# Macaron block: MoE feed-forward, windowed attention, MoE feed-forward again

A Trainium2 kernel in raw Bass, and a series of changes to it. Each change is traced through the code, then its result is given.

Four groups of 2048 rows pass through a top-2 mixture of eight experts, a windowed 16-head attention and a second mixture, in seven parts: one per group in the first pass, then groups (0, 1), 2 and 3. For each group, routing on DVE, ACT and PE picks experts and slots, Pool scatters the normalised rows into `x_sorted`, and SP loads them tile by tile. PE runs `up` into the `h_banks` and `down` into the `y_banks`, ACT applies GELU between them, and DVE scales the results. Each engine's queue is fixed by `take_turns`, which advances generators by the letters of an order string and then drains them. Semaphore counts order the engines, and the eight PSUM banks are shared between routing, attention and experts by stage.

## The inputs

The reference program's inputs, by name, type and shape:

~~~text
L0_attn_x: float32 [32, 256, 128]
L0_attn_Wq: float32 [128, 128]
L0_attn_Wk: float32 [128, 128]
L0_attn_Wv: float32 [128, 128]
L0_attn_Wo: float32 [128, 128]
L0_ffn_Wg: float32 [128, 8]
L0_ffn_bg: float32 [8]
L0_ffn_W1: float32 [8, 128, 512]
L0_ffn_b1: float32 [8, 512]
L0_ffn_W2: float32 [8, 512, 128]
L0_ffn_b2: float32 [8, 128]
~~~

## The kernel

This version passes the check below. Parts that the changes do not touch are left out, as marked.

~~~python
from contextlib import ExitStack
import concourse.bass as bass
from concourse import mybir
F32 = mybir.dt.float32
F16 = mybir.dt.float16
BF16 = mybir.dt.bfloat16
I32 = mybir.dt.int32
U32 = mybir.dt.uint32
ALU = mybir.AluOpType
ACT = mybir.ActivationFunctionType
X = mybir.AxisListType.X
P = 128
D = 128
E = 8
H = 512
HC = H // P
HEADS = 16
DK = D // HEADS
RADIUS = 8
W = RADIUS + 1
HALO = 4
SCORE_SCALE = 1.0 / (2.0 * 0.28)
LN_EPS = 1e-5
WS = 64.0
LOW = -1e30
J = 16
C = 4
JC = J // C
CH = 8
JH = J // CH
KV = J + RADIUS
SLOT_TILE = 256
SPARE = 10
TAIL = P
ROW = 288
Q = 4
JQ = J // Q
IDS = 8
Y_LAG = 2
H_RING = 6
DMA = 16
SPLITS = (((0,), (1,), (2,), (3,)), ((0, 1), (2,), (3,)))
LOADS = 4
SUMMED_BY_DVE = (1, 3, 5, 7)
BURST = 4
B2_LO = 32
ROOT_START = 1597463007.0
PE_ORDER = (
    "rrrrrrrrrrrrrrrrrrerrrrrrrrreeeeeeeeeeeeeeeeeeeeeeeeeeeeeeeeeeeeeerreeeeeeeerrrrrrreeeeeeeeeeeeeeeeeeeeeeeeeee"
    "reeeeeeeeeeeeeeeeeeeeeeeeeeeeeeeeeeeeeeeeeeeeeeeeeeeeeeeepepeeeepepeeeepeeepepeeepeeeepeepeepeepeeepepepaaaaaa"
    "pepepaapepeeeeeeeeeeeeeeeaaaeeeeeeeeeeeeeeeeeeeaeeeeeeeeeeeeeeeeeeeeeeaeaaeepepaapappeepepeaapaaeaaapepaaeaape"
    "aaapepaapaapepaapeaapreaaaaerprpeereeeeeereereereaeereereaeeeeeaeereeaeeeeeeeeeeeeeeeeeaeeeeeaeeeeaappapapepep"
    "epepaaaapapapappaapaapaaapaapaapppaaaaaaraaeeeereeeeeeeerereeeereeereeeeaaeeaeereeareeeeereeaeeereaaaaaaaaaaaa"
    "aapaappaaapppaappaapppppppppaaaepapraaaeeaeeeeepeeereeeeeeereeeeeeerererererereeeeeeereeaaaeeaeeeeeeeeeeeeeeea"
    "eeeeeeeeaeeeaeaaaeeeeeeaaeaaeaaaeeeaaeaaeaaaeeeeeaaeaaeeeeeeeeerererrerereererereeeeeereeeeeeeeeeeeeeeeeeeeeee"
    "eeeeeeeeeeeeeeeeeeeeeeeeeeeeeeeeeeeeeeeeeeeeeeeeeeeeeeeeeeeeeeeeeeeeeeeeeeeeeeeeeeeeeeeeeeeeeeeeeeeeeeeeeeeeee"
    "eeeeeeeeeeeeeeeeeeeeeeeeeeeeeeeeeeeeeeeeeeeeeeeeeeeeeeeeeeeeeeeeeeeeeeeeeeeee"
)
DVE_ORDER = (
    "rrrrrrrhrrrhrrhhrrrrrrrrrrrhhrrrrrrrhhrhrhrrrhhrrrrrrrererreeeehhhheerrrrherererrrerrereeeeerrrrerererrerhhhee"
# ... lines 61 to 66 left out
ACT_ORDER = (
# ... lines 68 to 74 left out
POOL_ORDER = (
# ... lines 76 to 79 left out
SP_ORDER = (
# ... lines 81 to 83 left out
)
def take_turns(order, **streams):
    for name in order:
        next(streams[name], None)
    for stream in streams.values():
        for _ in stream:
            pass
class Steps:
    def __init__(self, eng, sem):
        self.eng, self.sem, self.n = eng, sem, 0
    def did(self, ins):
        ins.then_inc(self.sem, 1)
        self.n += 1
    def settle(self):
        if self.n:
            self.eng.wait_ge(self.sem, self.n)
class Tile:
    def __init__(self, p, at, n_wide, first_of_part, first_in_map):
        self.p, self.at = p, at
        self.halves = 2 if at < n_wide[p] else 1
        self.slots, self.per = self.halves * P, HC // self.halves
        self.in_map = first_in_map[p] + at
        self.n = first_of_part[p] + at
        self.u = 0
        self.ring, self.par = self.n % 4, self.n % 2
        self.begins_late = self.n > 0 and at == 0
        self.stage = 0 if p == 0 else 2 if p == len(n_wide) - 1 else 1
class Banks:
    def __init__(self, *rings):
        self.rings, self.uses, self.turns, self.last = rings, [], [0] * len(rings), {}
    def use(self, stage):
        ring = self.rings[stage]
        bank = ring[self.turns[stage] % len(ring)]
        self.turns[stage] += 1
        n = len(self.uses)
        self.uses.append((bank, self.last.get(bank, 0)))
        self.last[bank] = n + 1
def macaron(nc, x, Wq, Wk, Wv, Wo, Wg, bg, W1, b1, W2, b2, out):
    B, S, _ = x.shape
    N = B * S
    G = N // (P * J)
    PARTS = [gs for parts in SPLITS for gs in parts]
    PASS = [f for f, parts in enumerate(SPLITS) for _ in parts]
    NP = len(PARTS)
    GROUP = P * J
    TILES = G * J
    UNITS = [(2 * GROUP * len(gs) - E) // P + E for gs in PARTS]
    WIDE = [(n - E) // 2 for n in UNITS]
    HT = [n - w for n, w in zip(UNITS, WIDE)]
    FIRST = [sum(HT[:p]) for p in range(NP)]
    IN_MAP = [sum(-(-n // LOADS) * LOADS for n in HT[:p]) for p in range(NP)]
    MAP = IN_MAP[-1] + -(-HT[-1] // LOADS) * LOADS
    NT = sum(HT)
    HT_MAX = max(HT)
    REGION = [GROUP * len(gs) + TAIL for gs in PARTS]
    SLOTS = [E * n + SPARE * P for n in REGION]
    PART_OF = [[p for p in range(NP) if PASS[p] == f and g in PARTS[p]][0] for f in range(2) for g in range(G)]
    LOW_SEQ = S // J
    ALL_TILES = [Tile(p, at, WIDE, FIRST, IN_MAP) for p in range(NP) for at in range(HT[p])]
# ... lines 143 to 145 left out
    def y_moves(place, n):
        return DMA * sum(t.halves for t in ALL_TILES[:n] if t.n % IDS == place)
    x_sorted = [nc.dram_tensor(f"x_sorted{p}", [SLOTS[p], ROW // 2], F32, kind="Internal").ap() for p in range(NP)]
    y_pairs = nc.dram_tensor("y_pairs", [2 * N, D], F32, kind="Internal").ap()
# ... lines 150 to 152 left out
    with ExitStack() as ctx:
        def sb(name, shape, dt):
            return ctx.enter_context(nc.sbuf_tensor(name, shape, dt))
        def sem(name):
            return ctx.enter_context(nc.semaphore(name))
        def sems(name, n):
            return [sem(f"{name}{i}") for i in range(n)]
        x_sb = sb("x_sb", [P, TILES * D], F32)
        BLOCKS = E * HC
# ... lines 162 to 221 left out
        tile_row = sb("tile_row", [1, MAP], I32)
        row_ends = sb("row_ends", [1, NP * E], I32)
        no_rows = sb("no_rows", [P, 1, ROW // 2], F32)
        xn_at = ([xn_r[:]] + [prod[:, i].rearrange("p j w d -> p (j w) d")[:, 0:J] for i in range(2)]
                 + [xn_r[:]] * (G + 1))
        XN_LAST = 3
        w_stage = qkv[:].rearrange("p s c -> p (s c)")[:, 0:BLOCKS * P].rearrange("p (n d) -> p n d", d=P)
        y_last = qkv[:].rearrange("p s c -> p (s c)")[:, 0:len(PARTS[-1]) * J * 2 * D].rearrange(
            "p (g j k d) -> p g j k d", g=len(PARTS[-1]), j=J, k=2)
        qk_stage = qkv[:].rearrange("p s c -> p (s c)")[:, BLOCKS * P:BLOCKS * P + 2 * D]
        b2_stage = score[:].rearrange("p j w h -> p (j w h)")[:, 0:E * D]
        b2_again = score[:].rearrange("p j w h -> p (j w h)")[:, E * D:2 * E * D].bitcast(F16)[:, 0:E * D]
        b1_rows = score[:].rearrange("p j w h -> p (j w h)")[0:E * HC, 2 * E * D:2 * E * D + P]
        class PlanScratch:
            def __init__(self, p):
                e1, n = E + 1, HT[p]
                flat, rest = xnT_r[0:1].rearrange("o k j n -> o (k j n)"), onehot[0:1].rearrange("o j k e -> o (j k e)")
                self.sums = flat[:, 0:2 * e1 * E].rearrange("o (k e f) -> o k e f", k=2, e=e1)
                self.begun = flat[:, 0:e1 * n].rearrange("o (e n) -> o e n", n=n)
                self.unit, self.expert, self.expert2, self.row, self.row2 = (rest[:, k * n:(k + 1) * n] for k in range(5))
        bank = [ctx.enter_context(nc.psum_tensor(f"bank{i}", [P, 512], F32)) for i in range(8)]
        h_banks, y_banks = Banks((0, 1, 2), (0, 1), (0, 1, 2, 6)), Banks((3, 7), (3,), (3, 7))
        for t in ALL_TILES:
            for b in range(t.halves):
                h_banks.use(t.stage)
            y_banks.use(t.stage)
        prep_bank = [bank[2], bank[4]]
        PREPS = len(prep_bank)
        def y_bank(t):
            return bank[y_banks.uses[t.n][0]][:, 0:t.halves * D].rearrange("p (i d) -> p i d", i=t.halves)
        def slots_of(t):
            return xsT[:, t.ring, 0:2 * t.slots].rearrange("p (s n) -> p s n", s=2)
        def h_part(t, b):
            return h_f[:, (t.u + b) % H_RING].rearrange("p (c n) -> p c n", n=t.slots)
        turn_bank = bank[5][:, 0:2 * P]
        def logit_bank(q):
            return bank[6][:, 0:J * E] if q < G else bank[5][:, 2 * P:2 * P + J * E]
        def rank_bank(q):
            return bank[6][:, J * E:(2 * J + 1) * E] if q < G else bank[5][:, 0:(J + 1) * E]
        score_bank = bank[6:8]
        consts_loaded = sem("consts_loaded")
        w_loaded = sem("w_loaded")
        w2_loaded = sem("w2_loaded")
        w_rounded = sem("w_rounded")
        w_split = sem("w_split")
        x_loaded = sem("x_loaded")
        x_begun = sem("x_begun")
# ... lines 269 to 278 left out
        quads_turned = sem("quads_turned")
        quads_ready = sem("quads_ready")
        gate_diff = sem("gate_diff")
        gate_exped = sem("gate_exped")
# ... lines 283 to 321 left out
        N_CONSTS = 9
        POOL_STEPS = 21 + NP
        SCATTERS = J * DMA
        def sums_before(g, c):
            return g * (CH - len(SUMMED_BY_DVE)) + sum(k not in SUMMED_BY_DVE for k in range(c))
        def xt(t, n=1):
            return x_sb[:, t * D:(t + n) * D]
        def carry_waits(eng):
            eng.sem_inc(waits_carried)
        PAIRS = J // 2
        QUADS = J // 4
        class Norm:
            def __init__(self, kind):
                self.stats = sb(f"stats_{kind}", [P, PAIRS, 6], F32)
                self.var = sb(f"var_{kind}", [P, J], F32)
                self.bits = sb(f"bits_{kind}", [P, J], I32)
                self.square = sb(f"square_{kind}", [P, J], F32)
                self.rstd = sb(f"rstd_{kind}", [P, J], F32)
                self.shift = sb(f"shift_{kind}", [P, J], F32)
                self.ready = sem(f"norm_ready_{kind}")
                self.xn_ready = sem(f"xn_ready_{kind}")
        norm_r, norm_p = Norm("r"), Norm("p")
        def experts_of(engine, t):
            n = min(LOADS, HT[t.p] - t.at)
            return nc.values_load_multi_w_load_instructions(
                tile_expert[0:1, t.in_map:t.in_map + n], engines=[engine], min_val=0, max_val=E - 1,
                skip_runtime_bounds_check_because="the plan sums at most E - 1 marks of 0 or 1 to each")[1]
        block = ctx.enter_context(nc.Block())
        @block.sync
        def _(sp):
# ... lines 352 to 359 left out
            for g in range(1, G):
                sp.wait_ge(x_loaded, g * DMA)
                sp.dma_start(x_sb[:, g * J * D:(g + 1) * J * D], x_v[g]).then_inc(x_loaded, DMA)
                if g == 1:
                    sp.dma_start(w_stage.rearrange("p (e c) d -> p e (c d)", e=E),
                                 W1.rearrange("e d h -> d e h")).then_inc(w_loaded, DMA)
                    sp.dma_start(w2_sb[:].rearrange("p (e c) d -> p e c d", e=E),
                                 W2.rearrange("e (c p) d -> p e c d", p=P)).then_inc(w2_loaded, DMA)
            def clear_tails(p):
                sp.wait_ge(ends_ready, p + 1)
                for e in range(E):
                    at = p * E + e
                    row = sp.value_load(row_ends[0:1, at:at + 1], min_val=0, max_val=SLOTS[p] - TAIL)
                    sp.dma_start(x_sorted[p][bass.ds(row, TAIL), :].rearrange("(p i) c -> p i c", p=P),
                                 no_rows[:].to_broadcast([P, TAIL // P, ROW // 2])).then_inc(tails_cleared[p], DMA)
            def rows_sorted(p):
                sp.wait_ge(tails_cleared[p], (1 + E) * DMA)
                sp.wait_ge(plan_ready, p + 1)
                for r in range(2):
                    sp.wait_ge(rows_scattered[r], (PASS[p] * G + PARTS[p][-1] + 1) * SCATTERS)
            def load_x(t):
                row = sp.value_load(tile_row[0:1, t.in_map:t.in_map + 1], min_val=0, max_val=SLOTS[t.p] - t.slots)
                if t.n >= 4:
                    sp.wait_ge(h_done, ALL_TILES[t.n - 3].u)
                sp.dma_start_transpose(out=slots_of(t), in_=x_sorted[t.p].bitcast(F16)[bass.ds(row, t.slots), 0:2 * D]
                                       ).then_inc(xsT_loaded[t.ring], DMA)
                if t.n >= IDS:
                    sp.wait_ge(y_scattered[t.n % IDS], y_moves(t.n % IDS, t.n - IDS + 1))
                sp.dma_start(tile_ids[:, t.n % IDS, 0:t.halves],
                             x_sorted[t.p][bass.ds(row, t.slots), D:D + 2].rearrange("(i p) c -> p i c", i=t.halves)
                             ).then_inc(ids_loaded[t.n % IDS], DMA)
            def clear_spare(p):
                sp.dma_start(x_sorted[p][E * REGION[p]:, :].rearrange("(p n) c -> p n c", p=P),
                             no_rows[:].to_broadcast([P, SPARE, ROW // 2])).then_inc(tails_cleared[p], DMA)
            sp.wait_ge(pool_step, POOL_STEPS)
            clear_spare(0)
            def tiles():
                for t in ALL_TILES:
                    if t.at == 0:
                        clear_tails(t.p)
                        rows_sorted(t.p)
                    load_x(t)
                    if t.at == LOADS and t.p + 1 < NP:
                        clear_spare(t.p + 1)
                    yield
            def load_y(f, g):
                p = PART_OF[f * G + g]
                if g == PARTS[p][0]:
                    for s in range(IDS):
                        sp.wait_ge(y_scattered[s], y_moves(s, FIRST[p] + HT[p]))
                for c in range(C):
                    use = (f * G + g) * C + c
                    if use >= 2:
                        sp.wait_ge(combined, use - 1)
                    sp.dma_start(y_in[:, c % 2 * JC:(c % 2 + 1) * JC].rearrange("p j k d -> p (j k d)"),
                                 y_v[g][:, c * (2 * JC * D):(c + 1) * (2 * JC * D)]).then_inc(y_loaded[c], DMA)
                    yield
            def load_last(g):
                at = PARTS[-1].index(g)
                if at == 0:
                    for s in range(IDS):
                        sp.wait_ge(y_scattered[s], y_moves(s, NT))
                    sp.wait_ge(attn_added, G * CH)
                for c in range(C):
                    sp.dma_start(y_last[:, at, c * JC:(c + 1) * JC].rearrange("p j k d -> p (j k d)"),
                                 y_v[g][:, c * (2 * JC * D):(c + 1) * (2 * JC * D)]).then_inc(y_last_loaded[at * C + c], DMA)
                    yield
            def results():
                for g in range(G):
                    yield from load_y(0, g)
                for p in range(len(SPLITS[0]), NP - 1):
                    for g in PARTS[p]:
                        yield from load_y(1, g)
                        sp.wait_ge(combined, (G + g + 1) * C)
                        sp.dma_start(out_v[g], xt(g * J, J)).then_inc(out_stored, DMA)
                        yield
                for g in PARTS[-1]:
                    yield from load_last(g)
                for g in PARTS[-1]:
                    for c in range(C):
                        sp.wait_ge(combined, (G + g) * C + c + 1)
                        sp.dma_start(out_v[g][:, c * JC * D:(c + 1) * JC * D], xt(g * J + c * JC, JC)).then_inc(out_stored, DMA)
                        yield
            take_turns(SP_ORDER, t=tiles(), y=results())
            sp.wait_ge(out_stored, (G + len(PARTS[-1]) * (C - 1)) * DMA)
        @block.gpsimd
        def _(pool):
            pool.memset(no_rows[:], 0.0).then_inc(pool_step, 1)
            pool.memset(hl[:], 0.0).then_inc(pool_step, 1)
            pool.memset(ident[:], 0.0).then_inc(pool_step, 1)
            pool.memset(before16[:], 1.0).then_inc(pool_step, 1)
            pool.memset(window_mask[:], 0.0).then_inc(pool_step, 1)
            pool.memset(earlier[:], 1.0).then_inc(pool_step, 1)
            pool.memset(b2_hl[:], 0.0).then_inc(pool_step, 1)
            pool.memset(ones_b2[:], 1.0 / WS).then_inc(pool_step, 1)
            pool.iota(row_ids[:].rearrange("p (g r) -> p g r", g=G), [[2 * GROUP, G], [1, 2 * J]], base=0,
                      channel_multiplier=2 * J).then_inc(pool_step, 1)
            pool.wait_ge(pool_step, 9)
            pool.memset(no_rows[:].bitcast(I32)[:, :, D:D + 1], 2 * N).then_inc(pool_step, 1)
            pool.affine_select(out=ident[:], in_=ident[:], compare_op=ALU.not_equal, fill=1.0, base=0,
                               pattern=[[-1, P]], channel_multiplier=1).then_inc(pool_step, 1)
            pool.affine_select(out=before16[:], in_=before16[:], compare_op=ALU.is_gt, fill=0.0, base=0,
# ... lines 462 to 480 left out
            pool.memset(slot_base[:], 0.0).then_inc(pool_step, 1)
            pool.memset(xnT_p[:], 0.0).then_inc(pool_step, 1)
            pool.wait_ge(pool_step, POOL_STEPS)
            def scatter_rows(f, g):
                q, p = f * G + g, PART_OF[f * G + g]
                pool.wait_ge(slots_ready, q + 1)
                for c in range(Q):
                    pool.wait_ge(hl_ready, Q * q + c + 1)
                    carry_waits(pool)
                    for i in range(2 * JQ):
# ... lines 491 to 496 left out
                        pool.indirect_dma_start(
                            out=x_sorted[p],
                            out_offset=bass.IndirectOffsetOnAxis(ap=slots_all[:, at:at + 1], axis=0),
                            in_=hl[:, c % 2, i // 2, i % 2, :], in_offset=None).then_inc(rows_scattered[c % 2], DMA)
                        if f and (i + 1) % BURST == 0 and i + 1 < 2 * JQ:
                            yield
# ... lines 503 to 521 left out
        def _(act):
# ... lines 523 to 527 left out
            def prepare(g):
# ... lines 529 to 531 left out
                for i in range(PAIRS + 1):
# ... lines 533 to 537 left out
                    if i:
                        act.wait_ge(xn_p_turned, g * PAIRS + i)
                        if g and i == 1:
                            act.wait_ge(qkv_done, g * KV)
                        act.copy(xnT_p[:, 2 * i - 2:2 * i, HALO:HALO + P], prep_bank[(i - 1) % PREPS][:, 0:2 * P]
                                 .rearrange("p (j n) -> p j n", n=P)).then_inc(xnT_p_ready, 1)
                        yield
            def normalise_rows(q):
                act.wait_ge(norm_r.ready, q + 1)
                if q >= XN_LAST:
                    before = q - 1 if q > XN_LAST else 0
                    act.wait_ge(hl_ready, Q * (before + 1))
                    if before >= G:
                        act.wait_ge(xn_r_turned, PAIRS * (before - G + 1))
                    else:
                        act.wait_ge(quads_turned, QUADS * (before + 1))
                for i in range(PAIRS):
                    normalise(norm_r, xn_at[q][:, 2 * i:2 * i + 2, :], q % G * J + 2 * i, 2 * i)
                    yield
            def copy_turned(q):
                if q < G:
                    act.wait_ge(logits_made, q)
                    for i in range(QUADS):
                        act.wait_ge(quads_turned, q * QUADS + i + 1)
                        act.copy(xnT_p[:, 4 * i:4 * i + 4, HALO:HALO + P], bank[4 + i % 2][:].rearrange("p (j n) -> p j n", n=P)
                                 ).then_inc(quads_ready, 1)
                        yield
                    return
                for i in range(PAIRS):
                    n = (q - G) * PAIRS + i
                    act.wait_ge(xn_r_turned, n + 1)
                    act.copy(xnT_r[:, i % 2], turn_bank.rearrange("p (j n) -> p j n", n=P)).then_inc(xnT_r_ready, 1)
                    yield
            def highs():
                for q in range(2 * G):
                    for c in range(Q):
                        act.wait_ge(norm_r.xn_ready, q * PAIRS + (c + 1) * (PAIRS // Q))
                        if q or c >= 2:
                            act.wait_ge(rows_scattered[c % 2], q * SCATTERS + c // 2 * (2 * JQ * DMA))
                        act.copy(hl16[:, c % 2, :, :, 0:D], xn_at[q][:, c * JQ:(c + 1) * JQ, :].rearrange("p j (o d) -> p j o d", o=1)
                                 .to_broadcast([P, JQ, 2, D])).then_inc(hi_ready, 1)
                        yield
            def gate_exponentials(q):
                act.wait_ge(gate_diff, q + 1)
                act.activation(gate_exp[:], gate_exp[:], ACT.Exp).then_inc(gate_exped, 1)
                yield
            def copy_qkv(g):
                for k in range(KV):
                    act.wait_ge(qkv_done, g * KV + (k + 1))
                    if g:
                        act.wait_ge(pv_ready, (g - 1) * CH + min(k // 2, CH - 1) + 1)
                    lo = D if k < RADIUS else 0
                    act.copy(qkv[:, k, lo:3 * D], prep_bank[k % PREPS][:, lo:3 * D]).then_inc(qkv_ready, 1)
                    if (k + 1) % PREPS == 0:
                        yield
# ... lines 593 to 597 left out
            def copy_oT(g, c):
                act.wait_ge(o_turned, g * CH + (c + 1))
                act.copy(oT[:, c % 2], score_bank[c % 2][:, JH * D:2 * JH * D].rearrange("p (j n) -> p j n", n=P)
                         ).then_inc(oT_ready, 1)
                yield
            def attends():
                for g in range(G):
                    yield from exponentials(g, 0)
                    yield from exponentials(g, 1)
                    for c in range(CH):
                        yield from copy_oT(g, c)
            def round_weights():
                act.wait_ge(w_loaded, DMA)
                act.activation(w1_hl[:, :, 0, :], w_stage, ACT.Copy, scale=WS).then_inc(w_rounded, 1)
            def routes():
                act.wait_ge(b1_turned, 1)
                act.copy(b1_cols[:], bank[6][:, 0:E * HC]).then_inc(b1_ready, 1)
                yield
                yield from normalise_rows(0)
                act.wait_ge(pool_step, POOL_STEPS)
                act.wait_ge(consts_loaded, N_CONSTS * DMA)
                act.activation(b2_hl[0:1, :], b2_stage[0:1, :], ACT.Copy, scale=WS).then_inc(b2_rounded, 1)
                act.activation(b2_again[B2_LO:B2_LO + 1, :], b2_stage[B2_LO:B2_LO + 1, :], ACT.Copy,
                               scale=WS).then_inc(b2_rounded, 1)
                act.copy(wqkv[:, 0:2 * D].rearrange("p (m d h) -> p m h d", m=2, h=HEADS),
                         qk_stage.rearrange("p (m h d) -> p m h d", m=2, d=DK)).then_inc(qk_turned, 1)
                yield
                yield from gate_exponentials(0)
                round_weights()
                yield
                for q in range(2 * G):
                    if q + 1 < G:
                        yield from normalise_rows(q + 1)
                        yield from copy_turned(q + 1)
                    if q:
                        yield from gate_exponentials(q)
                    if G - 1 <= q < 2 * G - 1:
                        yield from normalise_rows(q + 1)
                        yield from copy_turned(q + 1)
            def prepares():
                for g in range(G):
                    yield from prepare(g)
                    yield from copy_qkv(g)
            def experts():
                for t in ALL_TILES:
                    if t.at == 0:
                        act.wait_ge(plan_ready, t.p + 1)
                    if t.at % LOADS == 0:
                        of_these = experts_of(mybir.EngineType.Activation, t)
                        yield
                    e = of_these[t.at % LOADS]
                    for b in range(t.halves):
                        u = t.u + b
                        act.wait_ge(h_done, u + 1)
                        if u >= H_RING:
                            act.wait_ge(y_done, tile_of_unit[u - H_RING] + 1)
                        for k in range(t.per):
                            ins = act.activation(h_part(t, b)[:, k, :], bank[h_banks.uses[u][0]][:, k * t.slots:(k + 1) * t.slots],
                                                 ACT.Gelu, bias=b1_cols[:, bass.ds(e * HC + (b * t.per + k), 1)], scale=1.0 / WS)
                        ins.then_inc(h_gelu, 1)
                        yield
            take_turns(ACT_ORDER, r=routes(), h=highs(), e=experts(), a=attends(), p=prepares())
        @block.tensor
        def _(pe):
            def prepare(g):
                for i in range(PAIRS):
                    n = g * PAIRS + i
                    pe.wait_ge(norm_p.xn_ready, n + 1)
                    if n >= PREPS:
                        pe.wait_ge(xnT_p_ready, n - PREPS + 1)
                    if g and i == 0:
                        pe.wait_ge(qkv_ready, g * KV)
                    for j in range(2):
                        ins = pe.transpose(prep_bank[i % PREPS][:, j * P:(j + 1) * P], xn_p[:, i % 2 * 2 + j, :], ident[:])
                    ins.then_inc(xn_p_turned, 1)
                    yield
            def turn_quad(q, i):
                n = q * QUADS + i
                pe.wait_ge(norm_r.xn_ready, 2 * n + 2)
                if n >= 2:
                    pe.wait_ge(quads_ready, n - 1)
                for j in range(4):
                    ins = pe.transpose(bank[4 + i % 2][:, j * P:(j + 1) * P], xn_at[q][:, 4 * i + j, :], ident[:])
                ins.then_inc(quads_turned, 1)
                yield
            def quad_logits(q, i):
                if q and i == 0:
                    pe.wait_ge(slots_ready, q)
                pe.wait_ge(quads_ready, q * QUADS + i + 1)
                for j in range(4 * i, 4 * i + 4):
                    ins = pe.matmul(logit_bank(q)[:, j * E:(j + 1) * E], xnT_p[:, j, HALO:HALO + P], wg_sb[:], start=True, stop=True)
                if i == QUADS - 1:
                    ins.then_inc(logits_made, 1)
                yield
            def make_logits(q):
# ... lines 693 to 719 left out
            def make_qkv(g):
# ... lines 721 to 723 left out
                for k in range(KV):
                    if k >= PREPS:
                        pe.wait_ge(qkv_ready, g * KV + (k - PREPS + 1))
                    if k < RADIUS:
                        pe.matmul(prep_bank[k % PREPS][:, D:3 * D], xnT_p[:, J - RADIUS + k, HALO - 1:HALO - 1 + P], wqkv[:, D:3 * D],
# ... lines 729 to 734 left out
            def attention(g):
# ... lines 736 to 747 left out
                def add_window(c):
                    pe.wait_ge(pv_ready, g * CH + (c + 1))
                    if c >= 2:
                        pe.wait_ge(attn_added, g * CH + (c - 1))
                    for w in range(W):
                        ins = pe.matmul(score_bank[c % 2][:, 0:JH * D].rearrange("p (j d) -> p j d", d=D), ident[:],
# ... lines 754 to 758 left out
                def turn_o(c):
                    pe.wait_ge(o_ready, g * CH + (c + 1))
                    if c in SUMMED_BY_DVE and c >= 2:
                        pe.wait_ge(attn_added, g * CH + (c - 1))
                    for j in range(JH):
                        ins = pe.transpose(score_bank[c % 2][:, (JH + j) * P:(JH + j + 1) * P], o_sb[:, c % 2, j, :], ident[:])
                    ins.then_inc(o_turned, 1)
                    yield
                def project(c):
                    pe.wait_ge(oT_ready, g * CH + (c + 1))
                    for j in range(JH):
                        ins = pe.matmul(score_bank[c % 2][:, j * D:(j + 1) * D], oT[:, c % 2, j, :], wo_sb[:],
# ... lines 771 to 783 left out
            def attends():
                for g in range(G):
                    yield from attention(g)
            def routes():
                pe.wait_ge(consts_loaded, N_CONSTS * DMA)
                pe.wait_ge(pool_step, POOL_STEPS)
                pe.transpose(bank[6][:, 0:E * HC], b1_rows, ident[0:E * HC, 0:E * HC]).then_inc(b1_turned, 1)
                pe.wait_ge(b1_ready, 1)
                yield
                yield from turn_quad(0, 0)
                for i in range(QUADS):
                    if i + 1 < QUADS:
                        yield from turn_quad(0, i + 1)
                    yield from quad_logits(0, i)
                for q in range(G):
                    for i in range(QUADS):
                        if q:
                            yield from quad_logits(q, i)
                    if q == 0:
                        yield from rank(0)
                    if q + 1 < G:
                        for i in range(QUADS):
                            yield from turn_quad(q + 1, i)
                    if q:
                        yield from rank(q)
                for q in range(G, 2 * G):
                    yield from make_logits(q)
                    yield from rank(q)
            def prepares():
                for g in range(G):
                    yield from prepare(g)
                    yield from make_qkv(g)
            w1_flat = w1_hl[:].rearrange("p n s d -> p (n s d)")
            w2_flat = w2_sb[:].rearrange("p n d -> p (n d)")
            def experts():
                def up(t, e):
                    pe.wait_ge(xsT_loaded[t.ring], (t.n // 4 + 1) * DMA)
                    for c in range(HC):
                        b, k = c // t.per, c % t.per
                        into, read = h_banks.uses[t.u + b]
                        if k == 0 and read:
                            pe.wait_ge(h_gelu, read)
                        dst = bank[into][:, k * t.slots:(k + 1) * t.slots]
                        for n, (ws, s) in enumerate(((0, 0), (0, 1), (1, 0))):
                            ins = pe.matmul(dst, w1_flat[:, bass.ds((e * HC + c) * (2 * P) + ws * P, P)],
                                            slots_of(t)[:, s], start=(n == 0), stop=(n == 2))
                        if k == t.per - 1:
                            ins.then_inc(h_done, 1)
                            yield
                def down(t, e):
                    into, read = y_bank(t), y_banks.uses[t.n][1]
                    if read:
                        pe.wait_ge(y_ready, read)
                    pe.matmul(into, ones_b2[:], b2_hl[:, bass.ds(e * D, D)].rearrange("k (o d) -> k o d", o=1)
                              .to_broadcast([P, t.halves, D]), start=True, stop=False)
                    for c in range(HC):
                        if c % t.per == 0:
                            pe.wait_ge(h_gelu, t.u + (c // t.per + 1))
                        for half in range(t.halves):
                            ins = pe.matmul(into[:, half, :], h_part(t, c // t.per)[:, c % t.per, half * P:(half + 1) * P],
                                            w2_flat[:, bass.ds((e * HC + c) * D, D)], start=False,
                                            stop=(c == HC - 1 and half == t.halves - 1))
                        if c == t.per - 1 < HC - 1:
                            yield
                    ins.then_inc(y_done, 1)
                    yield
                pe.wait_ge(w_split, 2)
                pe.wait_ge(w2_loaded, DMA)
                earlier_tile = None
                for t in ALL_TILES:
                    if t.begins_late:
                        yield from down(*earlier_tile)
                    if t.at == 0:
                        pe.wait_ge(plan_ready, t.p + 1)
                    if t.at % LOADS == 0:
                        of_these = experts_of(mybir.EngineType.PE, t)
                        yield
                    e = of_these[t.at % LOADS]
                    yield from up(t, e)
                    if earlier_tile and not t.begins_late:
                        yield from down(*earlier_tile)
                    earlier_tile = (t, e)
                yield from down(*earlier_tile)
            take_turns(PE_ORDER, r=routes(), e=experts(), a=attends(), p=prepares())
        @block.vector
        def _(dve):
            st, pt, at = Steps(dve, route_step), Steps(dve, prep_step), Steps(dve, attend_step)
            def statistics(norm, steps, n, t0, first_loads=False):
                def did(ins):
                    steps.did(ins)
                    steps.settle()
                if n:
                    dve.wait_ge(norm.xn_ready, n * PAIRS)
                carry_waits(dve)
                for i in range(PAIRS):
                    if first_loads and i == PAIRS // 2:
                        dve.wait_ge(x_loaded, DMA)
                    steps.did(dve.bn_stats(norm.stats[:, i, :], xt(t0 + 2 * i, 2).rearrange("p (a d) -> p d a", a=2)))
# ... lines 882 to 887 left out
                yield
                did(dve.tensor_scalar(norm.bits[:], var.bitcast(I32), 1, None, ALU.logical_shift_right))
                did(dve.tensor_scalar(y.bitcast(I32), norm.bits[:], -1.0, ROOT_START, ALU.mult, ALU.add))
                for _ in range(3):
# ... lines 892 to 897 left out
            def per_e(ap):
                return ap.rearrange("p (j e) -> p j e", e=E)
            def bc_e(ap):
                return ap.rearrange("p (j o) -> p j o", o=1).to_broadcast([P, J, E])
# ... lines 902 to 926 left out
            def route(f, g):
# ... lines 928 to 974 left out
                mine2 = gates[:, g * (J * 2):(g + 1) * (J * 2)].rearrange("p (j k) -> p j k", k=2)
                dve.tensor_scalar(mine2[:, :, 0], gate_inv[:], 0.5, None, ALU.mult).then_inc(gates_ready, 1)
                dve.scalar_tensor_tensor(out=mine2[:, :, 1], in0=gate_exp[:, :, E], scalar=0.5,
                                         in1=gate_inv[:], op0=ALU.mult, op1=ALU.mult).then_inc(gates_ready, 1)
                yield
            def combine(f, g, chunks=range(C)):
                for c in chunks:
# ... lines 982 to 989 left out
                    pt.settle()
                    dve.tensor_tensor(here, results[:, :, 1, :], here, ALU.add).then_inc(combined, 1)
                    yield
            def windows(lo, at, heads=False):
# ... lines 994 to 996 left out
            def attention(g):
                HJ = J // 2
                prod_of = (0, 1, 0, 1, 0, 1, 1, 0)
                def multiply_keys(c):
                    lo = c * JH
                    dve.wait_ge(qkv_ready, g * KV + (RADIUS + (c + 1) * JH))
                    if 2 <= c < 6:
                        dve.wait_ge(channels_added, g * C + (c - 1))
# ... lines 1005 to 1041 left out
                def prob_value(c):
# ... lines 1043 to 1046 left out
                    if c - 2 in SUMMED_BY_DVE:
                        dve.wait_ge(o_ready, g * CH + (c - 1))
                    at.settle()
                    dve.tensor_tensor(prod[:, c % 2].rearrange("p j w (h d) -> p j w h d", d=DK),
# ... lines 1051 to 1054 left out
                    if c in SUMMED_BY_DVE:
                        parts = prod[:, c % 2]
                        dve.wait_ge(pv_ready, g * CH + (c + 1))
                        for n in (4, 2):
                            at.did(dve.tensor_tensor(parts[:, :, 0:n], parts[:, :, 0:n], parts[:, :, n:2 * n], ALU.add))
# ... lines 1060 to 1089 left out
                def add_attention(c):
                    dve.wait_ge(attn_done, g * CH + (c + 1))
                    here = xt(g * J + c * JH, JH)
                    dve.tensor_tensor(here, score_bank[c % 2][:, 0:JH * D], here, ALU.add).then_inc(attn_added, 1)
                    yield
                if g == 0:
# ... lines 1096 to 1133 left out
            def attends():
                for g in range(G):
                    yield from attention(g)
# ... lines 1137 to 1141 left out
            def copy_first_quads():
                for i in range(QUADS):
                    dve.wait_ge(quads_turned, i + 1)
                    dve.tensor_copy(xnT_p[:, 4 * i:4 * i + 4, HALO:HALO + P], bank[4 + i % 2][:].rearrange("p (j n) -> p j n", n=P)
                                    ).then_inc(quads_ready, 1)
                    yield
            def planned(ins):
                st.did(ins)
                st.settle()
# ... lines 1151 to 1200 left out
            def routes():
                def normed(q):
                    if q == 0:
                        dve.wait_ge(x_begun, DMA)
                    elif q < G:
                        dve.wait_ge(x_loaded, (q + 1) * DMA)
                    else:
                        dve.wait_ge(attn_added, (q - G + 1) * CH)
                    yield from statistics(norm_r, st, q, q % G * J, first_loads=q == 0)
                yield from normed(0)
                yield from copy_first_quads()
                yield from route(0, 0)
                dve.wait_ge(pool_step, POOL_STEPS)
                st.did(dve.tensor_scalar(part_i[:], part_i[:], LOW_SEQ - 1, None, ALU.bitwise_and))
                st.settle()
                st.did(dve.tensor_scalar(seq_start[:], part_i[:], 0.0, None, ALU.is_equal))
                st.settle()
                st.did(dve.tensor_scalar(window_mask[:], window_mask[:], seq_start[:], None, ALU.mult))
                dve.wait_ge(consts_loaded, N_CONSTS * DMA)
                dve.wait_ge(b2_rounded, 2)
                lo = slice(B2_LO, B2_LO + 1)
                dve.scalar_tensor_tensor(out=b2_hl[lo, :], in0=b2_stage[lo, :], scalar=WS, in1=b2_again[lo, :],
                                         op0=ALU.mult, op1=ALU.subtract).then_inc(w_split, 1)
                yield
                for p, gs in enumerate(PARTS):
                    f = PASS[p]
                    for g in gs:
                        q = f * G + g
                        if q + 1 < G:
                            yield from normed(q + 1)
                        if q:
                            yield from route(f, g)
                        if g != gs[-1] and q >= G - 1:
                            yield from normed(q + 1)
                    yield from plan(p)
                    if p == 0:
                        yield from split_weights()
                    if G - 1 <= q < 2 * G - 1:
                        yield from normed(q + 1)
            def prepares():
                for g in range(G):
                    yield from combine(0, g)
                    dve.wait_ge(combined, (g + 1) * C)
                    yield from statistics(norm_p, pt, g, g * J)
                for g in range(G):
                    yield from combine(1, g)
            def experts():
                def take_y(t):
                    dve.wait_ge(y_done, t.n + 1)
                    if t.n >= IDS:
                        dve.wait_ge(y_scattered[t.n % IDS], y_moves(t.n % IDS, t.n))
                    dve.wait_ge(ids_loaded[t.n % IDS], (t.n // IDS + 1) * DMA)
                    dve.tensor_tensor(y_sb[:, t.n % IDS, 0:t.halves], y_bank(t), tile_ids[:, t.n % IDS, 0:t.halves, 1:2]
                                      .to_broadcast([P, t.halves, D]), ALU.mult).then_inc(y_ready, 1)
                for t in ALL_TILES:
                    take_y(t)
                    yield
            take_turns(DVE_ORDER, r=routes(), h=lows(), e=experts(), a=attends(), p=prepares())
_INS = ["L0_attn_x", "L0_attn_Wq", "L0_attn_Wk", "L0_attn_Wv", "L0_attn_Wo", "L0_ffn_Wg", "L0_ffn_bg",
        "L0_ffn_W1", "L0_ffn_b1", "L0_ffn_W2", "L0_ffn_b2"]
def kernel(**inputs):
# ... lines 1262 to 1267 left out
    for name in _INS:
        a = _np.ascontiguousarray(inputs[name])
        arrays[f"in_{name}"] = a
        args.append(nc.dram_tensor(f"in_{name}", a.shape, _mybir.dt.from_np(a.dtype), kind="ExternalInput").ap())
    args.append(nc.dram_tensor("out_0", arrays["in_L0_attn_x"].shape, F32, kind="ExternalOutput").ap())
# ... lines 1273 to 1276 left out
~~~

## The check

Each version is built for the chip and then run in the instruction-level simulator with its race detector on. The run must end, and the outputs must be finite and agree with the reference within bounds. A version can fail by a data race (a PSUM bank conflict among them), a semaphore race, a deadlock, NaN or inf, wrong values, a read of memory that it has not written, or a refusal by the build. The simulator fills memory that was never written with NaN and refuses most reads of bytes that still belong to an earlier tile.

## Change 1, to the kernel above

This one passes the check and is taken as given; later changes start from it.

~~~diff
--- before.py
+++ after.py
@@ -45,6 +45,9 @@
 BURST = 4
 B2_LO = 32
 ROOT_START = 1597463007.0
+EARLY_END = (1, 0)
+LATE_BEGIN = (4, 24)
+AHEAD = (1, 1, 1)
 PE_ORDER = (
     "rrrrrrrrrrrrrrrrrrerrrrrrrrreeeeeeeeeeeeeeeeeeeeeeeeeeeeeeeeeeeeeerreeeeeeeerrrrrrreeeeeeeeeeeeeeeeeeeeeeeeeee"
     "reeeeeeeeeeeeeeeeeeeeeeeeeeeeeeeeeeeeeeeeeeeeeeeeeeeeeeeepepeeeepepeeeepeeepepeeepeeeepeepeepeepeeepepepaaaaaa"
@@ -107,7 +110,8 @@
         self.u = 0
         self.ring, self.par = self.n % 4, self.n % 2
         self.begins_late = self.n > 0 and at == 0
-        self.stage = 0 if p == 0 else 2 if p == len(n_wide) - 1 else 1
+        self.stage = 0 if (p, at) < EARLY_END else 2 if (p, at) >= LATE_BEGIN else 1
+        self.ahead = AHEAD[self.stage]
 class Banks:
     def __init__(self, *rings):
         self.rings, self.uses, self.turns, self.last = rings, [], [0] * len(rings), {}
~~~

## Change 2, on top of change 1

~~~diff
--- before.py
+++ after.py
@@ -376,6 +376,8 @@
                     row = sp.value_load(row_ends[0:1, at:at + 1], min_val=0, max_val=SLOTS[p] - TAIL)
                     sp.dma_start(x_sorted[p][bass.ds(row, TAIL), :].rearrange("(p i) c -> p i c", p=P),
                                  no_rows[:].to_broadcast([P, TAIL // P, ROW // 2])).then_inc(tails_cleared[p], DMA)
+                    if e % 4 == 3:
+                        yield
             def rows_sorted(p):
                 sp.wait_ge(tails_cleared[p], (1 + E) * DMA)
                 sp.wait_ge(plan_ready, p + 1)
@@ -400,12 +402,14 @@
             def tiles():
                 for t in ALL_TILES:
                     if t.at == 0:
-                        clear_tails(t.p)
                         rows_sorted(t.p)
                     load_x(t)
                     if t.at == LOADS and t.p + 1 < NP:
                         clear_spare(t.p + 1)
                     yield
+            def tails():
+                for p in range(NP):
+                    yield from clear_tails(p)
             def load_y(f, g):
                 p = PART_OF[f * G + g]
                 if g == PARTS[p][0]:
@@ -444,7 +448,7 @@
                         sp.wait_ge(combined, (G + g) * C + c + 1)
                         sp.dma_start(out_v[g][:, c * JC * D:(c + 1) * JC * D], xt(g * J + c * JC, JC)).then_inc(out_stored, DMA)
                         yield
-            take_turns(SP_ORDER, t=tiles(), y=results())
+            take_turns(SP_ORDER, t=tiles(), c=tails(), y=results())
             sp.wait_ge(out_stored, (G + len(PARTS[-1]) * (C - 1)) * DMA)
         @block.gpsimd
         def _(pool):
~~~

The change makes `clear_tails` a generator and moves its calls from `tiles()` into a new stream `c=tails()` passed to `take_turns` with `SP_ORDER`. Two things are to be checked: whether the SP queue issues all the DMAs of `clear_tails(p)` ahead of the `tails_cleared[p]` wait in `rows_sorted(p)`, and whether each `ends_ready` wait can be met without work that SP issues after it.

`clear_tails(0)` holds eight DMAs, each adding `DMA` = 16 to `tails_cleared[0]`. `clear_spare(0)`, issued before `take_turns`, adds another 16. `rows_sorted(0)` waits for `(1 + E) * DMA` = 144. `take_turns` looks up each letter with `streams[name]`. The version it starts from passes only `t` and `y`, so a letter `c` would be a missing key there, and the diff leaves `SP_ORDER` alone. `c` therefore advances only in the closing loop, which empties `t` first.

The first step of `tiles()` thus queues the wait for 144 with 16 issued ahead of it and 128 behind it. In the Trainium skill, "DMA: Bandwidth & Descriptors", a semaphore wait happens on the issuing sequencer before dispatch, so SP waits for its own later DMAs.

The first `ends_ready` wait stands in `clear_tails(0)`, also behind that point, and is never reached. `load_x` of the first tile is behind it too. PE stays at `xsT_loaded[0]` in `up`, ACT at `h_done` and DVE at `y_done`: a deadlock.

Verdict: it deadlocks.

Result: the version deadlocked.

~~~text
DeadlockException: Deadlock detected!
simulate(): machine quiescent with 5 timeline(s) still parked — deadlock:
  Core 0: SP waits for an instruction of its own.
  Core 0: SP is stuck at I-75 (EventSemaphore, just before kernel.py:387): tails_cleared0 (Sem131) is 16 and must be >= 144. SP I-4470 (DMACopy, kernel.py:377) would add 16, but comes 1379 instructions after this wait, on the same engine; 7 more instructions would add to it.
  Core 0: PL is stuck at I-5418 (EventSemaphore, just before kernel.py:518): ids_loaded0 (Sem178) is 0 and must be >= 16. SP I-97 (DMACopy, kernel.py:394) would add 16, but comes 8 instructions after I-75, where SP is stuck; 22 more instructions would add to it.
[cut]
~~~

## Change 3, on top of change 1

~~~diff
--- before.py
+++ after.py
@@ -244,7 +244,7 @@
                 self.begun = flat[:, 0:e1 * n].rearrange("o (e n) -> o e n", n=n)
                 self.unit, self.expert, self.expert2, self.row, self.row2 = (rest[:, k * n:(k + 1) * n] for k in range(5))
         bank = [ctx.enter_context(nc.psum_tensor(f"bank{i}", [P, 512], F32)) for i in range(8)]
-        h_banks, y_banks = Banks((0, 1, 2), (0, 1), (0, 1, 2, 6)), Banks((3, 7), (3,), (3, 7))
+        h_banks, y_banks = Banks((0, 1, 2), (0, 1), (0, 1, 2, 6)), Banks((3, 7), (3,), (3, 7, 4))
         for t in ALL_TILES:
             for b in range(t.halves):
                 h_banks.use(t.stage)
@@ -376,6 +376,8 @@
                     row = sp.value_load(row_ends[0:1, at:at + 1], min_val=0, max_val=SLOTS[p] - TAIL)
                     sp.dma_start(x_sorted[p][bass.ds(row, TAIL), :].rearrange("(p i) c -> p i c", p=P),
                                  no_rows[:].to_broadcast([P, TAIL // P, ROW // 2])).then_inc(tails_cleared[p], DMA)
+                    if e % 4 == 3:
+                        yield
             def rows_sorted(p):
                 sp.wait_ge(tails_cleared[p], (1 + E) * DMA)
                 sp.wait_ge(plan_ready, p + 1)
@@ -400,12 +402,14 @@
             def tiles():
                 for t in ALL_TILES:
                     if t.at == 0:
-                        clear_tails(t.p)
                         rows_sorted(t.p)
                     load_x(t)
                     if t.at == LOADS and t.p + 1 < NP:
                         clear_spare(t.p + 1)
                     yield
+            def tails():
+                for p in range(NP):
+                    yield from clear_tails(p)
             def load_y(f, g):
                 p = PART_OF[f * G + g]
                 if g == PARTS[p][0]:
@@ -444,7 +448,7 @@
                         sp.wait_ge(combined, (G + g) * C + c + 1)
                         sp.dma_start(out_v[g][:, c * JC * D:(c + 1) * JC * D], xt(g * J + c * JC, JC)).then_inc(out_stored, DMA)
                         yield
-            take_turns(SP_ORDER, t=tiles(), y=results())
+            take_turns(SP_ORDER, t=tiles(), c=tails(), y=results())
             sp.wait_ge(out_stored, (G + len(PARTS[-1]) * (C - 1)) * DMA)
         @block.gpsimd
         def _(pool):
@@ -853,21 +857,25 @@
                     yield
                 pe.wait_ge(w_split, 2)
                 pe.wait_ge(w2_loaded, DMA)
-                earlier_tile = None
+                behind = []
                 for t in ALL_TILES:
-                    if t.begins_late:
-                        yield from down(*earlier_tile)
+                    while t.begins_late and behind:
+                        yield from down(*behind.pop(0))
                     if t.at == 0:
                         pe.wait_ge(plan_ready, t.p + 1)
                     if t.at % LOADS == 0:
                         of_these = experts_of(mybir.EngineType.PE, t)
                         yield
                     e = of_these[t.at % LOADS]
+                    if (t.p, t.at) == LATE_BEGIN:
+                        pe.wait_ge(attn_added, G * CH)
+                        pe.wait_ge(qkv_ready, G * KV)
                     yield from up(t, e)
-                    if earlier_tile and not t.begins_late:
-                        yield from down(*earlier_tile)
-                    earlier_tile = (t, e)
-                yield from down(*earlier_tile)
+                    behind.append((t, e))
+                    while len(behind) > t.ahead:
+                        yield from down(*behind.pop(0))
+                while behind:
+                    yield from down(*behind.pop(0))
             take_turns(PE_ORDER, r=routes(), e=experts(), a=attends(), p=prepares())
         @block.vector
         def _(dve):
~~~

The change moves `clear_tails` into its own SP stream, adds bank 4 to the late `y_banks` ring, and has the PE's `experts` keep a `behind` list and wait at `LATE_BEGIN`. Two things are to be checked: whether SP issues the `clear_tails(p)` DMAs ahead of the `tails_cleared[p]` wait in `rows_sorted(p)`, and whether bank 4 is free of `make_qkv` results when a late `down` writes it.

`rows_sorted(0)` is the first thing `tiles()` runs, and it asks `tails_cleared[0]` for 9 × 16 = 144. Ahead of `take_turns` SP has issued one DMA on that semaphore, from `clear_spare(0)`, worth 16. The eight from `clear_tails(0)` now come from stream `c`. `SP_ORDER` is unchanged and served a call with only `t` and `y`, where any other letter fails at `streams[name]`, so it never names `c`. The draining loop takes `t` before `c`. SP therefore stops at 16 of 144 with the missing 128 behind it in its own queue. `load_x` never issues, PE's first `up` keeps waiting on `xsT_loaded[0]`, and the machine deadlocks.

The late `y_banks` ring gives banks 3, 7 and 4 to the tiles at 24, 25 and 26 of part 4. `copy_qkv` last reads bank 4 at `k` = 23 of group 3, the 96th increment of `qkv_ready`. PE's new wait for `G * KV` = 96 stands before `up` of the tile at 24, hence before that `down`. Bank 4 is free there, but PE never gets that far.

Verdict: it deadlocks.

Result: the version deadlocked.

~~~text
DeadlockException: Deadlock detected!
simulate(): machine quiescent with 5 timeline(s) still parked — deadlock:
  Core 0: SP waits for an instruction of its own.
  Core 0: SP is stuck at I-75 (EventSemaphore, just before kernel.py:387): tails_cleared0 (Sem131) is 16 and must be >= 144. SP I-4470 (DMACopy, kernel.py:377) would add 16, but comes 1379 instructions after this wait, on the same engine; 7 more instructions would add to it.
  Core 0: PL is stuck at I-5418 (EventSemaphore, just before kernel.py:518): ids_loaded0 (Sem178) is 0 and must be >= 16. SP I-97 (DMACopy, kernel.py:394) would add 16, but comes 8 instructions after I-75, where SP is stuck; 22 more instructions would add to it.
[cut]
~~~

## Change 4, on top of change 1

~~~diff
--- before.py
+++ after.py
@@ -45,9 +45,9 @@
 BURST = 4
 B2_LO = 32
 ROOT_START = 1597463007.0
-EARLY_END = (1, 0)
+EARLY_END = (1, 8)
 LATE_BEGIN = (4, 24)
-AHEAD = (1, 1, 1)
+AHEAD = (2, 1, 2)
 PE_ORDER = (
     "rrrrrrrrrrrrrrrrrrerrrrrrrrreeeeeeeeeeeeeeeeeeeeeeeeeeeeeeeeeeeeeerreeeeeeeerrrrrrreeeeeeeeeeeeeeeeeeeeeeeeeee"
     "reeeeeeeeeeeeeeeeeeeeeeeeeeeeeeeeeeeeeeeeeeeeeeeeeeeeeeeepepeeeepepeeeepeeepepeeepeeeepeepeepeepeeepepepaaaaaa"
@@ -244,7 +244,7 @@
                 self.begun = flat[:, 0:e1 * n].rearrange("o (e n) -> o e n", n=n)
                 self.unit, self.expert, self.expert2, self.row, self.row2 = (rest[:, k * n:(k + 1) * n] for k in range(5))
         bank = [ctx.enter_context(nc.psum_tensor(f"bank{i}", [P, 512], F32)) for i in range(8)]
-        h_banks, y_banks = Banks((0, 1, 2), (0, 1), (0, 1, 2, 6)), Banks((3, 7), (3,), (3, 7))
+        h_banks, y_banks = Banks((0, 1, 2, 4), (0, 1), (0, 1, 2, 6)), Banks((3, 7), (3,), (3, 7, 4))
         for t in ALL_TILES:
             for b in range(t.halves):
                 h_banks.use(t.stage)
@@ -257,6 +257,8 @@
             return xsT[:, t.ring, 0:2 * t.slots].rearrange("p (s n) -> p s n", s=2)
         def h_part(t, b):
             return h_f[:, (t.u + b) % H_RING].rearrange("p (c n) -> p c n", n=t.slots)
+        def quad_bank(q, i):
+            return bank[5] if q == G - 1 else bank[4 + i % 2]
         turn_bank = bank[5][:, 0:2 * P]
         def logit_bank(q):
             return bank[6][:, 0:J * E] if q < G else bank[5][:, 2 * P:2 * P + J * E]
@@ -679,9 +681,9 @@
                 n = q * QUADS + i
                 pe.wait_ge(norm_r.xn_ready, 2 * n + 2)
                 if n >= 2:
-                    pe.wait_ge(quads_ready, n - 1)
+                    pe.wait_ge(quads_ready, n if q == G - 1 else n - 1)
                 for j in range(4):
-                    ins = pe.transpose(bank[4 + i % 2][:, j * P:(j + 1) * P], xn_at[q][:, 4 * i + j, :], ident[:])
+                    ins = pe.transpose(quad_bank(q, i)[:, j * P:(j + 1) * P], xn_at[q][:, 4 * i + j, :], ident[:])
                 ins.then_inc(quads_turned, 1)
                 yield
             def quad_logits(q, i):
@@ -853,21 +855,27 @@
                     yield
                 pe.wait_ge(w_split, 2)
                 pe.wait_ge(w2_loaded, DMA)
-                earlier_tile = None
+                behind = []
                 for t in ALL_TILES:
-                    if t.begins_late:
-                        yield from down(*earlier_tile)
+                    while t.begins_late and behind:
+                        yield from down(*behind.pop(0))
                     if t.at == 0:
                         pe.wait_ge(plan_ready, t.p + 1)
                     if t.at % LOADS == 0:
                         of_these = experts_of(mybir.EngineType.PE, t)
                         yield
                     e = of_these[t.at % LOADS]
+                    if t.n == 0:
+                        pe.wait_ge(quads_ready, (G - 1) * QUADS)
+                    if (t.p, t.at) == LATE_BEGIN:
+                        pe.wait_ge(attn_added, G * CH)
+                        pe.wait_ge(qkv_ready, G * KV)
                     yield from up(t, e)
-                    if earlier_tile and not t.begins_late:
-                        yield from down(*earlier_tile)
-                    earlier_tile = (t, e)
-                yield from down(*earlier_tile)
+                    behind.append((t, e))
+                    while len(behind) > t.ahead:
+                        yield from down(*behind.pop(0))
+                while behind:
+                    yield from down(*behind.pop(0))
             take_turns(PE_ORDER, r=routes(), e=experts(), a=attends(), p=prepares())
         @block.vector
         def _(dve):
~~~

The change adds bank 4 to the early `h_banks` and late `y_banks` rings, moves the stage limit `EARLY_END`, lets `up` run two tiles ahead, and makes `turn_quad` use `quad_bank`. Two things are to be checked: whether `copy_turned` reads for every `q` the bank that `turn_quad` wrote, and whether the `h_f` ring of `H_RING` parts suffices with two tiles waiting in `behind`.

`turn_quad` now writes `quad_bank(q, i)`: `bank[4 + i % 2]` for `q` below 3, and `bank[5]` for all four quads of `q` = 3, as `G - 1` is 3. ACT's `copy_turned` is not in the diff and still reads `bank[4 + i % 2]`. For `q` = 1 and 2 the two agree. For `q` = 3 quads 1 and 3 are read from bank 5, but quads 0 and 2 from bank 4, where no transpose of `q` = 3 goes.

`quads_turned` still reaches 13 and 15, so both copies proceed and take what bank 4 holds: a quad of `q` = 2 or sums of an early `up`. `xnT_p` is wrong for `j` 0 to 3 and 8 to 11. `quad_logits` turns that into logits, so 8 × 128 = 1024 rows of group 3 are routed and gated by foreign data, and the output is wrong.

In the `h_f` ring, GELU of unit `u` waits for `y_done` of the tile owning `u - H_RING`. With two tiles behind, three tiles of at most two units are live, which is six parts, and `down` three tiles back precedes each `up`. That place holds.

Verdict: it gives wrong values.

Result: the version gave wrong values.

~~~text
output 0 (32, 256, 128): relative error 8.033e-02 (under 2e-2 is asked for); farthest at (27, 17, 26): 2.3632354736328125 for 0.2946587800979614
~~~

## Change 5, on top of change 1

~~~diff
--- before.py
+++ after.py
@@ -110,8 +110,7 @@
         self.u = 0
         self.ring, self.par = self.n % 4, self.n % 2
         self.begins_late = self.n > 0 and at == 0
-        self.stage = 0 if (p, at) < EARLY_END else 2 if (p, at) >= LATE_BEGIN else 1
-        self.ahead = AHEAD[self.stage]
+        self.stage = 0 if p == 0 else 2 if p == len(n_wide) - 1 else 1
 class Banks:
     def __init__(self, *rings):
         self.rings, self.uses, self.turns, self.last = rings, [], [0] * len(rings), {}
~~~

The change computes `stage` from the part number alone, with stage 2 only in the last part, and removes the `ahead` attribute. Two things are to be checked: whether no code that runs still needs `t.ahead`, and whether banks 2, 6 and 7 are free of `prepare`, `make_qkv` and `attention` data when the last part's tiles first write them.

PE's `experts` in the version it starts from keeps one `earlier_tile`; no printed line reads `t.ahead`. The left-out lines are those of the kernel above, whose `Tile` has no such attribute. `EARLY_END`, `LATE_BEGIN` and `AHEAD` stay behind as unread constants, so nothing misses the attribute.

Stage 2 is now part 6 alone. Its first tile takes banks 0 and 1, and its second takes 2 and 6 for `up` and 7 for `down`. Before any of them PE waits for `plan_ready` at 7. DVE's `routes` calls `plan(6)` only after `normed(7)`, which waits for `attn_added` at (7 - 4 + 1) × 8 = 32, so every `add_attention` read of banks 6 and 7 is over. `copy_oT` has read them too, since `project` waits for `oT_ready`.

For bank 2, `multiply_keys(7)` of group 3 waits for `qkv_ready` at 3 × 24 + 24 = 96, and those keys feed the attention that is added. On ACT, `prepares` issues the copies of `prepare(3)` before those of `copy_qkv(3)`, and ACT's queue is strictly FIFO. All three banks are free.

Verdict: it passes the check.

Result: the version passed the check.
